# A change to a kernel

A Trainium2 kernel in raw Bass. Each change is traced through the code before it is run; then its result is given, and at the end why.

## The kernel

This version passes the check below. Parts that the changes do not touch are left out, as marked.

~~~python
from contextlib import ExitStack
import concourse.bass as bass
from concourse import mybir
F32 = mybir.dt.float32
F32R = mybir.dt.float32r
BF16 = mybir.dt.bfloat16
I32 = mybir.dt.int32
ALU = mybir.AluOpType
ACT = mybir.ActivationFunctionType
AX_X = mybir.AxisListType.X
P = 128
EPS = 1e-5
# ... lines 13 to 21 left out
def build(nc, t, out):
    NB, S, D = t["x"].shape
    DI = t["L0_attn_W_out"].shape[0]
    NH = t["L0_attn_D"].shape[0]
    TAPS, _, CC = t["L0_attn_conv_w"].shape
    NS = (CC - DI) // 2
    NPAIR = NB // 2
    assert (S, D, DI, NH, TAPS, NS) == (P, P, 2 * P, 2, 4, 64)
# ... lines 30 to 34 left out
    with ExitStack() as ctx:
        own = [ctx]
        def sb(name, shape, dt=F32):
            return own[-1].enter_context(nc.sbuf_tensor(name, shape, dt))
        def sem(name):
            return ctx.enter_context(nc.semaphore(name))
        def sem2(name):
            return [sem(name + "0"), sem(name + "1")]
        bank = [ctx.enter_context(nc.psum_tensor(f"bank{i}", [P, 512], F32)) for i in range(8)]
        ident = sb("ident", [P, P])
        x_nat = sb("x_nat", [P, NB, D])
        minus_half = sb("minus_half", [P, 2])
        eps_pool = sb("eps_pool", [P, 2])
        spare_pool = sb("spare_pool", [1, 1])
        spare_dve = sb("spare_dve", [1, 1])
        xr = [[sb(f"xr{p}{j}", [P, D]) for j in range(2)] for p in range(2)]
# ... lines 51 to 56 left out
        TOPK = 2
        TOKENS = NB * S
        CAP = TOKENS + P
        WIDE = D + 2
        rw_nat = sb("rw_nat", [NE, D])
        rw_T = sb("rw_T", [P, NE])
        before = sb("before", [P, P], BF16)
# ... lines 64 to 67 left out
        place = sb("place", [P, NB, TOPK])
        row = [[sb(f"row{p}{k}", [P, 2, WIDE]) for k in range(TOPK)] for p in range(2)]
# ... lines 70 to 75 left out
        top_f = [sb(f"top_f{p}", [P, 2, TOPK]) for p in range(2)]
        hot = [sb(f"hot{p}", [P, 2, TOPK, NE]) for p in range(2)]
        both = [sb(f"both{p}", [P, 2, NE], BF16) for p in range(2)]
        pos = [sb(f"pos{p}", [P, 2, NE]) for p in range(2)]
        picked = [sb(f"picked{p}", [P, 2, TOPK, NE]) for p in range(2)]
        slot_f = [sb(f"slot_f{p}", [P, 2 * TOPK]) for p in range(2)]
        slot_i = [sb(f"slot_i{p}", [P, 2 * TOPK], I32) for p in range(2)]
# ... lines 83 to 90 left out
        after = sb("after", [P, P], F32R)
# ... lines 92 to 101 left out
        w_out = sb("w_out", [P, NH, D])
# ... lines 103 to 128 left out
        pr = [[sb(f"pr{p}{j}", [P, D]) for j in range(2)] for p in range(2)]
# ... lines 130 to 136 left out
        wx_nat = {k: sb(f"{k}_nat", [P, D]) for k in ("wq", "wk", "wv", "wo")}
        wx_T = {k: sb(f"{k}_T", [P, D]) for k in ("wq", "wk", "wv", "wo")}
# ... lines 139 to 141 left out
        a_in = [sb(f"a_in{p}", [P, 2, 2, D]) for p in range(2)]
# ... lines 143 to 166 left out
        NTILE = TOKENS * TOPK // P + NE - 1
# ... lines 168 to 171 left out
        parts = nc.dram_tensor("parts", (TOKENS * TOPK + 2 * NE * P, D), F32, kind="Internal").ap()
        tile_no = sb("tile_no", [P, 1])
        ntile = sb("ntile", [P, NE])
        sums = [sb(f"sums{i}", [P, 4 + NE]) for i in range(4)]
        e_part = sb("e_part", [P, NE])
        coef = sb("coef", [P, NE])
        passed = sb("passed", [P, NE])
        passed_c = sb("passed_c", [P, NE])
        tile_e = sb("tile_e", [P, 1])
        tile_r = sb("tile_r", [P, 1])
        tile_rc = sb("tile_rc", [P, 2])
        tile_tab = sb("tile_tab", [1, 2, P], I32)
        tile_row, tile_col = tile_tab[:, 0, :], tile_tab[:, 1, :]
        experts_ws = ExitStack()
        own.append(experts_ws)
        w_rest = sb("w_rest", [P, NE - 2, 3, FC, P])
        w_nat += [[w_rest[:, b, k, :, :] for k in range(3)] for b in range(NE - 2)]
        w_all = sb("w_all", [P, 3, NE * F])
        xs_in = [sb(f"xs_in{q}", [P, WIDE]) for q in range(DEPTH)]
        w_place = [sb(f"w_place{q}", [P, 2]) for q in range(DEPTH)]
        half_x = [sb(f"half_x{q}", [P, D]) for q in range(DEPTH)]
        xeT = [sb(f"xeT{q}", [P, P]) for q in range(DEPTH)]
        w_now = [sb(f"w_now{q}", [P, 2, F]) for q in range(DEPTH)]
        sg = [sb(f"sg{q}", [P, F]) for q in range(2)]
        hid = [sb(f"hid{q}", [P, F]) for q in range(2)]
        y_out = [sb(f"y_out{q}", [P, D]) for q in range(DEPTH)]
        part_i = [sb(f"part_i{q}", [P, 1], I32) for q in range(DEPTH)]
        experts_ws.close()
        own.pop()
# ... lines 201 to 210 stand in the diff
        f_o = [sb(f"f_o{q}", [P, 4, D]) for q in range(NQ)]
        s_w = sem("weights_loaded")
        s_win, s_cb, s_cw = sem("w_in_loaded"), sem("conv_bias_loaded"), sem("conv_weights_loaded")
        s_xl = f_ld = [sem(f"x_or_parts_loaded{g}") for g in range(NB // 4)]
        s_pool = sem("pool_consts")
        s_prep = sem("dve_prep")
        s_xtr = sem("x_transposed")
        s_xT = sem("xT_ready")
        s_dtps = sem("dt_psum")
        s_dt = sem("dt_ready")
        s_dtx = sem("dt_exp")
        split_hi, split_lo = sem("split_hi"), sem("split_lo")
        bc_ps, z_ps, x_ps = sem("bc_ps"), sem("z_ps"), sem2("x_ps")
        t_bc_r, z_ev, t_x_r = sem("t_bc_r"), sem("z_ev"), sem2("t_x_r")
        bc_gated, x_gated, xdt_r = sem("bc_gated"), sem2("x_gated"), sem2("xdt_r")
        ua_r, sg_ps, e_r = sem2("ua_r"), sem2("sg_ps"), sem2("e_r")
        w_raw, w_r = sem2("w_raw"), sem2("w_r")
        y_ps, y_r, sq_r = sem2("y_ps"), sem2("y_r"), sem2("sq_r")
        o_ps, o_ev, sq_added = sem2("o_ps"), sem2("o_ev"), sem2("sq_added")
        rg_r = sem("rg_r")
        ln_x, ln_s, ln_v, ln_r, ln_d = sem("ln_x"), sem("ln_s"), sem("ln_v"), sem("ln_r"), sem("ln_done")
        ln_e = sem("ln_e")
        s_wx = sem("attn_weights_loaded")
        s_wT = sem("attn_weights_T")
        s_wTr = sem("attn_weights_T_ready")
        a_ld = sem2("a_loaded")
        tr_ps, aT_r, qk_ps, qa_r, q_st, v_ps, v_r = (sem(n) for n in ("tr_ps", "aT_r", "qk_ps", "qa_r", "q_split", "v_ps", "v_r"))
        scr_w, st_ld = sem2("scratch_written"), [sem2(f"stack_loaded{p}") for p in range(2)]
        s_ps, red = sem2("s_ps"), sem("red")
        nm_s, nmT_ps, nmT_r, max_ld = sem("nm_split"), sem("nmT_ps"), sem("nmT_r"), sem2("max_rows_loaded")
        t_ps, p_r, pv_ps = sem("t_ps"), sem("p_r"), sem("pv_ps")
        lnz, inv_r, an_r, o2_ps = (sem(n) for n in ("ln_of_sum", "inv_r", "an_r", "o2_ps"))
        spare_w = sem("spare_written")
        early_done = sem("early_phases_done")
        c3, rw_ld = sem("consts3"), sem("rw_loaded")
        pad_w = sem("pad_rows_written")
        row_c, r_tr, r_T, r_lg = sem("row_copied"), sem("r_tr"), sem("r_T"), sem("r_logits")
        rt, r_ex, r_cnt, r_slot, sc_d = sem("rt_chain"), sem("r_ex"), sem("r_cnt"), sem("r_slot"), sem2("scattered")
        tab, tab_ps = sem("table_chain"), sem("table_turned")
        wn_ld = [sem(f"expert_loaded{b}") for b in range(2)] + [sem("other_experts_loaded")]
        wn_tr, wn_taken = sem("wn_tr"), [sem(f"wn_taken{k}") for k in range(3)]
        xs_ld = [sem(f"xs_loaded{q}") for q in range(DEPTH)]
        m_tr, m_x, m_place, m_g, m_u = (sem(n) for n in ("m_tr", "m_x", "m_place", "m_g", "m_u"))
# ... lines 254 to 260 stand in the diff
            eng.drain().then_inc(early_done, 1)
            eng.wait_ge(early_done, 5)
        turned = ((bank[1], bank[2], bank[3]), (bank[4], bank[5], bank[6]))
        C0 = D
        def wait(eng, s, v):
            if not isinstance(v, int) or v > 0:
                eng.wait_ge(s, v)
        rest_of_qk = qk_rest[:, :, :].rearrange("p a (j s) -> p (a j) s", s=S)
        def part_of_qk(p, i):
            return qk_part[p][:, :, :, i, :].rearrange("p a j s -> p (a j) s")
        def wait_apart(eng, s, v, written=0):
            eng.wait_ge(s, v)
            if eng is nc.gpsimd:
                wait(eng, spare_w, written)
                nc.gpsimd.tensor_tensor(spare_pool[:, :], minus_half[0:1, 0:1], minus_half[0:1, 0:1], ALU.add).then_inc(spare_w, 1)
            else:
                nc.vector.memset(spare_dve[:, :], 0.0)
        def tiles(eng, *steps):
            def rounds(turn):
                for u in range(DEPTH):
                    for step, ahead in steps:
                        i = turn * DEPTH + u + ahead
                        if not isinstance(turn, int) or 0 <= i < NTILE:
                            step(i, (u + ahead) % DEPTH, turn + (u + ahead) // DEPTH)
            rounds(-1)
            rounds(0)
            with eng.Fori(1, ROUNDS - 1) as turn:
                rounds(turn)
            rounds(ROUNDS - 1)
            rounds(ROUNDS)
        def rounds_of_pairs(eng, half, turn_first):
            def a_round(n, p, turn):
                for j in range(2):
                    half(n, p, turn, j, lambda k: not isinstance(n, int) or 0 <= n + k < NPAIR)
            for n in range(-1, 4):
                a_round(n, n % 2, n // 2)
            with eng.Fori(2, NPAIR // 2 - 1) as i:
                a_round(i * 2, 0, i)
                a_round(i * 2 + 1, 1, i)
            for n in range(NPAIR - 2, NPAIR):
                a_round(n, n % 2, n // 2)
            turn_first()
            last_half(half, 0)
        def last_half(half, i):
            n = NPAIR + i // 2
            half(n, n % 2, n // 2, i % 2, lambda k: 0 <= n + k < NPAIR)
        def pair_at(n, p, turn, k):
            return n + k, (p + k) % 2, turn + (p + k) // 2
        def pairs(eng, body):
            body(0, 0, True, True, 0)
            body(1, 1, True, True, 0)
            with eng.Fori(1, NPAIR // 2 - 1) as i:
                body(i * 2, 0, True, True, i)
                body(i * 2 + 1, 1, True, True, i)
# ... lines 315 to 321 stand in the diff
                sp.dma_start(x_nat[:, 4 * g:4 * g + 4, :], x_rows[:, 4 * g:4 * g + 4, :]).then_inc(s_xl[g], 16)
            load_x(0)
            sp.dma_start(w_in[:, :], t["L0_attn_W_in"]).then_inc(s_win, 16)
            sp.dma_start(cb[:, :], t["L0_attn_conv_b"][None, :].to_broadcast([P, CC])).then_inc(s_cb, 16)
            load_x(1)
            load_x(2)
            sp.dma_start(cw[:, :, :].rearrange("p k c -> p (k c)"),
                         t["L0_attn_conv_w"].rearrange("k a c -> a (k c)").to_broadcast([P, TAPS * CC])).then_inc(s_cw, 16)
            for g in range(3, NB // 4):
                load_x(g)
            for k in ("wq", "wk", "wv", "wo"):
                sp.dma_start(wx_nat[k][:, :], t["L0_xattn_" + k]).then_inc(s_wx, 16)
            sp.dma_start(rw_nat[:, :], t["L0_ffn_router_w"]).then_inc(rw_ld, 16)
            sp.wait_ge(c3, C2N)
            for e in range(NE):
                sp.dma_start(slots[e * CAP:(e + 1) * CAP, :].rearrange("(b p) w -> p b w", p=P),
                             pad_rows[:, e:e + 1, :].to_broadcast([P, CAP // P, WIDE])).then_inc(pad_w, 16)
            sp.dma_start(slots[PAD_ROW:PAD_ROW + NE * P, :].rearrange("(b p) w -> p b w", p=P), pad_rows[:, NE:2 * NE, :]).then_inc(pad_w, 16)
            def load_a(n, p):
                if isinstance(n, int):
                    sp.wait_ge(ln_d, min(n + 1, NPAIR))
                if not isinstance(n, int) or n >= 2:
                    sp.wait_ge(tr_ps, n - 1)
                sp.dma_start(a_in[p][:, 0, :, :], x_nat[:, bass.ds(n * 2, 2), :]).then_inc(a_ld[p], 16)
                sp.dma_start(a_in[p][:, 1, :, :], ctx_rows[:, bass.ds(n * 2, 2), :]).then_inc(a_ld[p], 16)
            def spread(n, p, k):
                sp.wait_ge(q_st, 3 * n + 3)
                if isinstance(n, int) and n < 2:
                    ones_beside(p)
                w = scr[p]
                sp.dma_start(w[0, 0:2 * NPART, :, :].rearrange("i r s -> r i s"),
                             qk_part[p][:, 0, :, :, :].rearrange("r j i s -> r (j i) s")).then_inc(scr_w[p], 16)
                for j in range(2):
                    for slot, parts_ in ((0, NPART), (NPART, 2)):
                        sp.dma_start(w[1, 5 * j + slot:5 * j + slot + parts_, :, :].rearrange("i r s -> r i s"),
                                     qk_part[p][:, 1, j, 0:parts_, :]).then_inc(scr_w[p], 16)
                sp.wait_ge(scr_w[p], k * 80 + 80)
            def restack(n, p, j):
                if not isinstance(n, int) or n >= 2:
                    sp.wait_ge(t_ps, 8 * n - 12 + 4 * j)
                for s_ in range(NPART):
                    for a, first in ((0, NPART * j), (1, 5 * j + s_)):
                        sp.dma_start(stack[p][a][24 * s_:24 * s_ + 24, j, :, :],
                                     scr[p][a, first:first + NPART, :, :].rearrange("i (d h) s -> (i d) h s", h=HEADS)).then_inc(st_ld[p][j], 16)
            def ones_beside(p):
                sp.dma_start(stack[p][1][KROWS:KROWS + NMAX, :, :, :].rearrange("r j h s -> r (j h) s"),
                             ones_rows[0:NMAX, None, 0:S].to_broadcast([NMAX, 2 * HEADS, S])).then_inc(max_ld[p], 16)
# ... lines 369 to 379 left out
            def load_weight(e, k):
                src = srcs[k][bass.ds(e, 1), :, :] if not isinstance(e, int) else srcs[k][e:e + 1, :, :]
                src = src.rearrange("e (c f) d -> f (e c) d" if k < 2 else "e h (c f) -> h (e c) f", c=FC)
                if isinstance(e, int):
                    sp.dma_start(w_nat[e][k][:, :, :], src).then_inc(wn_ld[e], 16)
                else:
                    sp.dma_start(w_rest[:, bass.ds(e - 2, 1), k, :, :].rearrange("p e c f -> p (e c) f"), src).then_inc(wn_ld[2], 16)
# ... lines 387 to 389 left out
            sp.wait_ge(ln_d, NPAIR)
            with sp.Fori(1, NPAIR // 2 - 1) as i:
# ... lines 392 to 399 left out
            hand_over(sp)
            sp.wait_ge(tab, TABN)
            cols, rows_at = {}, {}
            def find_places(i, q, turn):
                if q == 0:
                    for table, most, to in ((tile_col, (NE - 1) * F, cols), (tile_row, PAD_ROW + (NE - 1) * P, rows_at)):
                        _, got = nc.values_load_multi_w_load_instructions(
                            table[0:1, bass.ds(i, DEPTH)], engines=[mybir.EngineType.SP], min_val=0, max_val=most,
                            skip_runtime_bounds_check_because="the table holds columns and rows of tiles in these bounds")
                        for k in range(DEPTH):
                            to[k] = got[k]
                    if isinstance(i, int) and i == 0:
                        for k in range(3):
                            sp.wait_ge(wn_taken[k], NE)
            def load_tile(i, q, turn):
                wait(sp, m_u, i - DEPTH + 1)
                wait(sp, m_place, i - DEPTH + 1)
                wait(sp, m_half, i - DEPTH + 1)
                sp.dma_start(w_now[q][:, :, :], w_all[:, 0:2, bass.ds(cols[q], F)]).then_inc(xs_ld[q], 16)
                if isinstance(i, int) and i == 0:
                    for k in range(2):
                        sp.wait_ge(sc_d[k], 16 * 4 * NPAIR // 2)
                sp.dma_start(xs_in[q][:, :], slots[bass.ds(rows_at[q], P), :]).then_inc(xs_ld[q], 16)
            tiles(sp, (find_places, 0), (load_tile, 0))
            for q in range(DEPTH):
                sp.wait_ge(p_sc[q], 16 * len(range(q, NTILE, DEPTH)))
            by_token = parts[0:TOKENS * TOPK, :].rearrange("(k g s m) d -> s k g m d", k=TOPK, s=P, m=4)
            def load_y(g):
                for k in range(TOPK):
                    sp.dma_start(y_in[g % NQ][:, k, :, :], by_token[:, k, g, :, :]).then_inc(f_ld[g % NQ], 16)
            for g in range(NG):
# ... lines 431 to 436 stand in the diff
        def _(pool):
            written = [0]
            def const(tile, fills, value):
                if written[0]:
                    pool.wait_ge(s_pool, written[0])
                nc.gpsimd.memset(tile, value).then_inc(s_pool, 1)
                for op, base, pattern, cm, fill in fills:
                    written[0] += 1
                    pool.wait_ge(s_pool, written[0])
                    nc.gpsimd.affine_select(out=tile, in_=tile, compare_op=op, fill=fill, base=base,
                                            pattern=pattern, channel_multiplier=cm).then_inc(s_pool, 1)
                written[0] += 1
            const(ident_bf[:, :], [(ALU.not_equal, 0, [[-1, P]], 1, 1.0)], 0.0)
            const(ident[:, :], [(ALU.not_equal, 0, [[-1, P]], 1, 1.0)], 0.0)
            const(after_f[:, :], [(ALU.is_gt, 0, [[-1, P]], 1, 0.0)], 1.0)
            const(upto[:, :, :], [(ALU.is_ge, 0, [[0, 2 * NH], [1, P]], -1, 0.0)], 1.0)
            const(future[:, :, :], [(ALU.is_gt, 0, [[0, NH], [-1, P]], 1, 0.0)], NEG)
            const(ones_f[:, :], [], 1.0)
            const(ones_rows[:, :], [], 1.0)
            for p in range(2):
                const(xh[p][:, :, :].bitcast(F32), [], 0.0)
                const(xl[p][:, :, :].bitcast(F32), [], 0.0)
            const(minus_half[:, :], [], -0.5)
            const(eps_pool[:, :], [], EPS)
            assert written[0] == POOL1, written[0]
            for j in range(2):
                const(nm_part[j][:, :, :], [], 0.0)
            const(ones_pad[:, :], [], 0.0)
# ... lines 465 to 485 left out
            const3(nc.gpsimd.iota(place[:, :, :], pattern=[[S, NB], [TOKENS, TOPK]], base=0, channel_multiplier=1, allow_small_or_imprecise_dtypes=True))
            const3(nc.gpsimd.memset(pad_rows[:, :, 0:D + 1], 0.0))
            const3(nc.gpsimd.iota(pad_rows[:, :, D + 1], pattern=[[P, 2 * NE]], base=TOKENS * TOPK, channel_multiplier=1, allow_small_or_imprecise_dtypes=True))
            assert made[0] == C2N
            def ua_step(n, j):
                wait(pool, sg_ps[j], n)
                parts_now = dt_parts[:, bass.ds(n * 2 + j, 1), :, :].bitcast(F32).rearrange("p b i h -> p (b i h)")
                nc.gpsimd.tensor_tensor(ua[j][:, :, :, :].rearrange("p i h s -> p (i h) s"), upto[:, :, :],
                                        parts_now[:, :, None].to_broadcast([P, 2 * NH, S]), ALU.mult).then_inc(ua_r[j], 1)
            def skip_step(n, j):
                pool.wait_ge(w_raw[j], n + 1)
                nc.gpsimd.tensor_tensor(w_sb[j][:, :, :], w_sb[j][:, :, :], d_diag[:, :, :],
                                        ALU.add).then_inc(w_r[j], 1)
# ... lines 499 to 502 left out
            def sum_heads(n, j):
                pool.wait_ge(sq_r[j], n + 1)
                wait(pool, o_ps[j], n)
                nc.gpsimd.tensor_tensor(sq_sum[j][:, :], sq_sb[j][:, 0, :], sq_sb[j][:, 1, :], ALU.add).then_inc(sq_added[j], 1)
# ... lines 507 to 509 left out
            def ln_rstd(n, p, base):
                pool.wait_ge(ln_v, (n + base) * 2 + 2)
                nc.gpsimd.tensor_tensor(v_eps[p][:, :], mv[p][:, :, 1], eps_pool[:, :], ALU.add).then_inc(ln_e, 1)
# ... lines 513 to 535 left out
            def half(n, p, turn, j, has):
                if j == 1 and has(-1):
                    ln_rstd(n - 1, 1 - p, NPAIR)
                if j == 1 and has(-2):
                    for b in range(2):
                        for k in range(TOPK):
# ... lines 542 to 560 left out
        def _(pe):
            def keep_busy(number):
                for _ in range(number):
                    pe.matmul(bank[7][:, :], ident_bf[:, :], ident_bf[:, None, :].to_broadcast([P, 4, P]), start=True, stop=True)
# ... lines 565 to 567 left out
            for g in range(NB // 4):
                keep_busy({0: 0, 3: 6}.get(g, 1))
# ... lines 570 to 572 left out
                for k in range(4):
                    last = pe.transpose(bank[g % 2][:, k * P:(k + 1) * P], x_nat[:, 4 * g + k, :], ident[:, :])
# ... lines 575 to 581 left out
            for k, name in enumerate(("wq", "wk", "wv", "wo")):
                last = pe.transpose(bank[4][:, k * P:(k + 1) * P], wx_nat[name][:, :], ident[:, :])
            last.then_inc(s_wT, 4)
            pe.wait_ge(rw_ld, 16)
            pe.transpose(bank[5][:, 0:NE], rw_nat[:, :], ident[0:NE, 0:NE]).then_inc(s_wT, 1)
            pe.wait_ge(s_prep, PREP_FRONT)
            pe.wait_ge(s_pool, POOL1)
            def front_tr(n, p, k):
# ... lines 590 to 594 left out
                for a in range(2):
                    for j in range(2):
                        last = pe.transpose(bank[0][:, (2 * a + j) * P:(2 * a + j + 1) * P], a_in[p][:, a, j, :], ident[:, :])
# ... lines 598 to 662 left out
            def oo(n, p, j):
# ... lines 664 to 668 left out
                for h in range(NH):
                    pe.matmul(bank[7][:, 0:D], y_sb[j][:, h, :], w_out[:, h, :], start=(h == 0), stop=(h == 1))
                pe.wait_ge(sq_added[j], n + 1)
                pe.matmul(bank[7][:, D:D + 1], sq_sum[j][:, :], ones_f[:, :], start=True, stop=True).then_inc(o_ps[j], 1)
# ... lines 673 to 749 left out
            def out_proj(n, j):
# ... lines 751 to 755 left out
                pe.matmul(bank[7][:, 0:D], att[j][:, :], wx_T["wo"][:, :], start=True, stop=True).then_inc(o2_ps, 1)
            pe.wait_ge(s_wTr, 4)
            pe.wait_ge(s_pool, POOLN)
            def turn_x2(n, p):
                pe.wait_ge(row_c, n + 1)
                wait(pe, v_r, n + 3 if not isinstance(n, int) else min(n + 3, NPAIR))
                for j in range(2):
                    last = pe.transpose(bank[0][:, j * P:(j + 1) * P], row[p][0][:, j, 0:D], ident[:, :])
# ... lines 764 to 817 left out
            def turn_expert(e):
                pe.wait_ge(wn_ld[min(e, 2)], 48 if e < 2 else 48 * (NE - 2))
                for k in range(3):
# ... lines 821 to 823 left out
                    for c in range(FC):
                        last = pe.transpose(turned[e % 2][k][:, c * P:(c + 1) * P], w_nat[e][k][:, c, :], ident[:, :])
                    last.then_inc(wn_tr, 1)
            def turn_table():
                pe.wait_ge(tab, TABN - 1)
                for i in range(2):
                    last = pe.transpose(bank[0][0:1, 2 * P + i * P:3 * P + i * P], tile_rc[:, i:i + 1], ident[:, :])
# ... lines 831 to 840 left out
            pe.wait_ge(tab, TABN)
            def turn_tile(i, q, turn):
                pe.wait_ge(xs_ld[q], turn * 32 + 32)
                wait(pe, m_x, i)
                pe.transpose(bank[0][:, 0:P], xs_in[q][:, 0:D], ident[:, :]).then_inc(m_tr, 1)
            cols = {}
            def find_cols(i, q, turn):
                if q % 2 == 0:
                    first = i - 1 if not isinstance(i, int) or i else 0
                    number = 2 if not isinstance(i, int) or i else 1
                    _, got = nc.values_load_multi_w_load_instructions(
                        tile_col[0:1, bass.ds(first, number)], engines=[mybir.EngineType.PE], min_val=0, max_val=(NE - 1) * F,
                        skip_runtime_bounds_check_because="the table holds min(expert, NE - 1) * F")
                    for k in range(number):
                        cols[k - number + 2] = got[k]
            def gate_up(i, q, turn):
                pe.wait_ge(m_x, i + 1)
                for k, b, s_, free in ((0, bank[1], m_g, m_sg), (1, bank[2], m_u, m_hid)):
                    wait(pe, free, i)
                    for c in range(FC):
                        last = pe.matmul(b[:, c * P:(c + 1) * P], w_now[q][:, k, c * P:(c + 1) * P], xeT[q][:, :], start=True, stop=True)
                    last.then_inc(s_, 1)
            def down(i, q, turn):
                mine = w_all[:, 2:3, bass.ds(cols[1 - q % 2], F)]
                pe.wait_ge(m_hid, i + 1)
                wait(pe, m_y, i)
                for c in range(FC):
                    last = pe.matmul(bank[4][:, 0:D], hid[q % 2][:, c * P:(c + 1) * P], mine[:, 0, c * P:(c + 1) * P],
# ... lines 869 to 878 stand in the diff
            nc.scalar.preload_act_table_set("natural_log_exp_and_others")
            for dst, name in ((a_log, "A_log"), (dt_bias, "dt_bias"), (d_skip, "D")):
                act.dma_start(dst[:, :], t["L0_attn_" + name][None, :].to_broadcast([P, NH])).then_inc(s_w, 16)
            act.dma_start(w_out[:, :, :], t["L0_attn_W_out"].rearrange("(h p) e -> p h e", p=P)).then_inc(s_w, 16)
            with nc.allow_non_contiguous_dma(reason="256 scales, once"):
                act.dma_start(nscale[:, :], t["L0_attn_norm_scale"].rearrange("(h p) -> p h", p=P)).then_inc(s_w, 16)
            for g in range(NB // 4):
                act.wait_ge(s_xtr, g + 1)
                nc.scalar.activation(xT[:, 4 * g:4 * g + 4, :], bank[g % 2][:, :].rearrange("p (b s) -> p b s", b=4),
                                     ACT.Copy).then_inc(s_xT, 1)
            act.wait_ge(s_w, 16 * 5)
            nc.scalar.activation(a_neg[:, :], a_log[:, :], ACT.Exp)
            def hi(n, p):
                if not isinstance(n, int) or n >= 2:
                    act.wait_ge(x_ps[1], n - 1)
                nc.scalar.activation(xh[p][:, :, TAPS - 1:TAPS - 1 + S], xT[:, bass.ds(n * 2, 2), :], ACT.Copy).then_inc(split_hi, 1)
            act.wait_ge(s_pool, POOL1)
            hi(0, 0)
            hi(1, 1)
            act.wait_ge(s_dt, 1)
            nc.scalar.activation(dt_e[:, :, :], dt_v[:, :, :], ACT.Abs).then_inc(s_dtx, 1)
            act.wait_ge(s_dtx, 1)
            nc.scalar.activation(dt_e[:, :, :], dt_e[:, :, :], ACT.Exp, scale=-1.0).then_inc(s_dtx, 1)
            act.wait_ge(s_dtx, 2)
            nc.scalar.activation(dt_e[:, :, :], dt_e[:, :, :], ACT.Ln, bias=1.0).then_inc(s_dtx, 1)
            nc.scalar.preload_act_table_set("exp_and_others")
            def tanh_bc(n):
                act.wait_ge(bc_ps, n + 1)
# ... lines 907 to 1019 left out
            def copy_row(n, p, turn):
                act.wait_ge(ln_d, NPAIR + n + 1)
                wait(act, sc_d[p], turn * 64)
                for k in range(TOPK):
                    nc.scalar.activation(row[p][k][:, :, 0:D], x_nat[:, bass.ds(n * 2, 2), :], ACT.Copy)
                    last = nc.scalar.activation(row[p][k][:, :, D + 1], place[:, bass.ds(n * 2, 2), k], ACT.Copy)
# ... lines 1026 to 1063 left out
                    act.wait_ge(wn_tr, e * 3 + k + 1)
                    if e == 1 and k == 1:
                        act.wait_ge(wn_taken[k], 1)
                    nc.scalar.activation(w_all[:, k, e * F:(e + 1) * F], turned[e % 2][k][:, :], ACT.Copy).then_inc(wn_taken[k], 1)
            rounds_of_pairs(act, half, lambda: turn_expert(0))
            hand_over(act)
            last_half(half, 1)
            turn_expert(1, (0,))
            last_half(half, 2)
            turn_expert(1, (1, 2))
            turn_expert(2, (0,))
            last_half(half, 3)
            turn_expert(2, (1, 2))
            turn_expert(3, (0, 1, 2))
            nc.scalar.preload_act_table_set("silu_and_others")
            for e in range(4, NE):
                turn_expert(e)
            def turn_copy(i, q, turn):
                act.wait_ge(m_tr, i + 1)
                wait(act, m_u, i - DEPTH + 1)
                wait(act, m_y, i - DEPTH + 1)
                nc.scalar.activation(xeT[q][:, :], bank[0][:, 0:P], ACT.Copy).then_inc(m_x, 1)
                nc.scalar.activation(half_x[q][:, :], xs_in[q][:, 0:D], ACT.Copy, scale=0.5).then_inc(m_half, 1)
            def silu(i, q, turn):
                act.wait_ge(m_g, i + 1)
                wait(act, m_hid, i - 1)
                nc.scalar.activation(sg[q % 2][:, :], bank[1][:, :], ACT.Silu).then_inc(m_sg, 1)
            tiles(act, (turn_copy, 1), (silu, 0))
# ... lines 1092 to 1102 stand in the diff
            for g in range(NG):
                rstd(g)
                if g:
                    normalise_out(g - 1)
            normalise_out(NG - 1)
        @block.vector
        def _(dve):
            made = [0]
            def prep(ins):
                made[0] += 1
                ins.then_inc(s_prep, 1)
                dve.wait_ge(s_prep, made[0])
            dve.wait_ge(s_win, 16)
            prep(nc.vector.tensor_copy(wz_h[:, :], w_in[:, 0:DI]))
            prep(nc.vector.tensor_tensor(wz_l[:, :], w_in[:, 0:DI], wz_h[:, :].bitcast(F32), ALU.subtract))
            dve.wait_ge(s_cb, 16)
            prep(nc.vector.tensor_copy(cb_part[0][:, :], cb[:, :]))
            prep(nc.vector.tensor_tensor(cb_rest[:, :], cb[:, :], cb_part[0][:, :], ALU.subtract))
            prep(nc.vector.tensor_copy(cb_part[1][:, :], cb_rest[:, :]))
            prep(nc.vector.tensor_tensor(cb_part[2][:, :], cb_rest[:, :], cb_part[1][:, :], ALU.subtract))
            dve.wait_ge(s_pool, 10)
            prep(nc.vector.tensor_scalar(cb_rows[:, :], cb_part[0][:, :], ident[:, 0:1], None, ALU.mult))
            for i in (1, 2):
                prep(nc.vector.scalar_tensor_tensor(out=cb_rows[:, :], in0=cb_part[i][:, :], scalar=ident[:, i:i + 1],
                                                    in1=cb_rows[:, :], op0=ALU.mult, op1=ALU.add))
            dve.wait_ge(s_cw, 16)
            for k in range(TAPS):
                prep(nc.vector.tensor_tensor(wconv[:, k, :], cw[:, k, :], w_in[:, ZX:ZX + CC], ALU.mult))
# ... lines 1131 to 1146 left out
            nc.vector.tensor_tensor(dt_v[:, :, :], bank[6][:, 0:NB * NH].rearrange("p (b h) -> p b h", h=NH),
                                    dt_bias[:, None, :].to_broadcast([P, NB, NH]), ALU.add).then_inc(s_dt, 1)
            for h in range(NH):
                prep(nc.vector.tensor_scalar(w_out[:, h, :], w_out[:, h, :], nscale[:, h:h + 1], None, ALU.mult))
                prep(nc.vector.tensor_scalar(d_diag[:, h, :], ident[:, :], d_skip[:, h:h + 1], None, ALU.mult))
            assert made[0] == PREP, made[0]
            dve.wait_ge(s_dtx, 3)
            nc.vector.scalar_tensor_tensor(out=dt_v[:, :, :], in0=dt_v[:, :, :], scalar=0.0, in1=dt_e[:, :, :],
                                           op0=ALU.max, op1=ALU.add).then_inc(s_dt, 1)
            dve.wait_ge(s_dt, 2)
            nc.vector.tensor_scalar(dt_half[:, :, :], dt_v[:, :, :], 0.5, None, ALU.mult).then_inc(s_dt, 1)
            nc.vector.scalar_tensor_tensor(out=dt_a[:, :, :], in0=dt_v[:, :, :], scalar=-1.0,
                                           in1=a_neg[:, None, :].to_broadcast([P, NB, NH]), op0=ALU.mult,
                                           op1=ALU.mult).then_inc(s_dt, 1)
# ... lines 1161 to 1164 left out
            def gate_bc(n, p):
# ... lines 1166 to 1168 left out
                for half, dst in ((0, b_sb[p][0:NS, :]), (NS, c_sb[p][0:NS, :])):
                    last = nc.vector.scalar_tensor_tensor(out=dst, in0=t_bc[half:half + NS, :], scalar=1.0,
                                                          in1=bank[0][half:half + NS, 0:2 * S], op0=ALU.add, op1=ALU.mult)
                last.then_inc(bc_gated, 1)
            def gate_x(n, j):
                dve.wait_ge(t_x_r[j], n + 1)
                wait(dve, xdt_r[j], n)
                nc.vector.scalar_tensor_tensor(out=x_s[j][:, :], in0=t_x[j][:, :], scalar=1.0, in1=bank[2 + j][:, 0:DI],
                                               op0=ALU.add, op1=ALU.mult).then_inc(x_gated[j], 1)
            def w_step(n, j):
                dve.wait_ge(e_r[j], n + 1)
                wait(dve, y_ps[j], n)
                nc.vector.scalar_tensor_tensor(out=w_sb[j][:, :, :], in0=e_sb[j][:, :, :], scalar=0.25,
                                               in1=bank[4 + j][:, None, 0:S].to_broadcast([P, NH, S]),
                                               op0=ALU.mult, op1=ALU.mult).then_inc(w_raw[j], 1)
            def y_step(n, p, j):
# ... lines 1185 to 1188 left out
                nc.vector.tensor_tensor(y_sb[j][:, :, :], z_sb[p][:, :, j * S:(j + 1) * S],
                                        bank[6][:, 0:NH * S].rearrange("p (h s) -> p h s", h=NH), ALU.mult).then_inc(y_r[j], 1)
            def o_step(n, p, j):
                dve.wait_ge(o_ps[j], n + 1)
                nc.vector.tensor_copy(pr[p][j][:, :], bank[7][:, 0:D])
                nc.vector.tensor_scalar(ss_eps[p][:, j:j + 1], bank[7][:, D:D + 1], EPS, None, ALU.add).then_inc(o_ev[j], 1)
# ... lines 1195 to 1201 left out
            def ln_first(n, p):
                dve.wait_ge(rg_r, n + 1)
                for j in range(2):
                    nc.vector.scalar_tensor_tensor(out=xr[p][j][:, None, :], in0=pr[p][j][:, None, :], scalar=r_gate[p][:, j:j + 1],
                                                   in1=x_nat[:, bass.ds(n * 2 + j, 1), :], op0=ALU.mult, op1=ALU.add).then_inc(ln_x, 1)
            def ln_norm(n, p, base):
                dve.wait_ge(ln_r, n + base + 1)
                for j in range(2):
                    last = nc.vector.tensor_scalar(x_nat[:, bass.ds(n * 2 + j, 1), :], xr[p][j][:, None, :], mv[p][:, j, 0:1],
                                                   r_ln[p][:, j:j + 1], ALU.subtract, ALU.mult)
# ... lines 1212 to 1262 left out
            def split_max(n, j):
                m = n * 2 + j
                dve.wait_ge(red, m * 4 + 4)
                nc.vector.tensor_scalar(nm_part[j][:, 0, :], mx[j][:, :], -1.0, None, ALU.mult).then_inc(nm_s, 1)
                dve.wait_ge(nm_s, m * 2 + 1)
                nc.vector.scalar_tensor_tensor(out=nm_part[j][:, 1, :], in0=mx[j][:, :], scalar=-1.0, in1=nm_part[j][:, 0, :],
                                               op0=ALU.mult, op1=ALU.subtract).then_inc(nm_s, 1)
            def normalise(n, j):
# ... lines 1271 to 1273 left out
                nc.vector.tensor_tensor(att[j][:, :], bank[6][:, 0:P], inv[j][:, :], ALU.mult).then_inc(an_r, 1)
            def residual(n, p, j):
                m = n * 2 + j
                dve.wait_ge(o2_ps, m + 1)
                nc.vector.tensor_tensor(xr[p][j][:, None, :], x_nat[:, bass.ds(m, 1), :], bank[7][:, None, 0:D], ALU.add).then_inc(ln_x, 1)
# ... lines 1279 to 1287 left out
            def route_top(n, p):
# ... lines 1289 to 1292 left out
                link(n, 4, nc.vector.tensor_tensor(ex[p][:, :, 0:NE], lg[p][:, :, :], top[p][:, :, 0:1].to_broadcast([P, 2, NE]), ALU.subtract))
                link(n, 5, nc.vector.tensor_tensor(ex[p][:, :, NE], top[p][:, :, 1], top[p][:, :, 0], ALU.subtract))
            def route_hot(n, p):
                link(n, 6, nc.vector.tensor_copy(top_f[p][:, :, :], top_i[p][:, :, 0:TOPK]))
                link(n, 7, nc.vector.tensor_tensor(hot[p][:, :, :, :].rearrange("p b k e -> p (b k) e"),
                                                   top_f[p][:, :, :].rearrange("p b k -> p (b k)")[:, :, None].to_broadcast([P, 2 * TOPK, NE]),
                                                   iota_e[:, None, :].to_broadcast([P, 2 * TOPK, NE]), ALU.is_equal))
                link(n, 8, nc.vector.tensor_tensor(both[p][:, :, :], hot[p][:, :, 0, :], hot[p][:, :, 1, :], ALU.add))
            def route_count(n, p):
                dve.wait_ge(r_cnt, n + 1)
                link(n, 9, nc.vector.tensor_tensor(pos[p][:, :, :], bank[7][:, C0:C0 + 2 * NE].rearrange("p (b e) -> p b e", e=NE),
                                                   base[:, None, :].to_broadcast([P, 2, NE]), ALU.add))
                link(n, 10, nc.vector.tensor_tensor(base[:, :], bank[7][:, C0 + 2 * NE:C0 + 3 * NE], base[:, :], ALU.add))
            def route_rows(n, p, turn):
                link(n, 11, nc.vector.tensor_tensor(picked[p][:, :, :, :], hot[p][:, :, :, :],
                                                    pos[p][:, :, None, :].to_broadcast([P, 2, TOPK, NE]), ALU.mult))
                link(n, 12, nc.vector.tensor_reduce(slot_f[p][:, :], picked[p][:, :, :, :].rearrange("p b k e -> p (b k) e"), AX_X, ALU.add))
                dve.wait_ge(r_ex, n + 1)
                link(n, 13, nc.vector.tensor_reduce(esum[p][:, :], ex[p][:, :, 0:NE], AX_X, ALU.add))
                wait(dve, sc_d[p], turn * 64)
                link(n, 14, nc.vector.reciprocal(row[p][0][:, :, D], esum[p][:, :]))
                link(n, 15, nc.vector.tensor_tensor(row[p][1][:, :, D], row[p][0][:, :, D], ex[p][:, :, NE], ALU.mult))
# ... lines 1315 to 1362 left out
            nc.vector.tensor_scalar(e_part[:, :], e_base[:, :], -1.0 / P, (P - 1) / (2.0 * P), ALU.mult, ALU.add).then_inc(tab, 1)
# ... lines 1364 to 1374 left out
            link(nc.vector.scalar_tensor_tensor(out=ntile[:, :], in0=base[:, :], scalar=1.0 / P, in1=e_part[:, :], op0=ALU.mult, op1=ALU.add))
            link(nc.vector.tensor_scalar(sums[0][:, 4:4 + NE], ntile[:, :], ROUND, ROUND, ALU.add, ALU.subtract))
            for i, by in enumerate((1, 2, 4)):
                link(nc.vector.tensor_tensor(sums[i + 1][:, 4:4 + NE], sums[i][:, 4:4 + NE], sums[i][:, 4 - by:4 - by + NE], ALU.add))
            link(nc.vector.tensor_scalar(coef[:, :], sums[0][:, 4:4 + NE], -float(P), float(CAP), ALU.mult, ALU.add))
            link(nc.vector.tensor_tensor(passed[:, :], sums[3][:, 4:4 + NE], tile_no[:, 0:1].to_broadcast([P, NE]), ALU.is_le))
            link(nc.vector.tensor_reduce(tile_e[:, :], passed[:, :], AX_X, ALU.add))
            link(nc.vector.tensor_tensor(passed_c[:, :], passed[:, :], coef[:, :], ALU.mult))
            link(nc.vector.tensor_reduce(tile_r[:, :], passed_c[:, :], AX_X, ALU.add))
            link(nc.vector.scalar_tensor_tensor(out=tile_rc[:, 0:1], in0=tile_no[:, :], scalar=float(P), in1=tile_r[:, :],
                                                op0=ALU.mult, op1=ALU.add))
            link(nc.vector.tensor_scalar(tile_rc[:, 1:2], tile_e[:, :], float(NE - 1), float(F), ALU.min, ALU.mult))
            assert at[0] == TABN - 1, at
            dve.wait_ge(tab_ps, 1)
            nc.vector.tensor_copy(tile_tab[:, :, :].rearrange("o i t -> o (i t)"), bank[0][0:1, 2 * P:4 * P]).then_inc(tab, 1)
            for e in range(4, NE):
                turn_expert(e)
            def keep_place(i, q, turn):
                dve.wait_ge(m_x, i + 1)
                wait(dve, m_y, i - DEPTH + 1)
                nc.vector.tensor_copy(w_place[q][:, :], xs_in[q][:, D:D + 2]).then_inc(m_place, 1)
            def mul_up(i, q, turn):
                dve.wait_ge(m_sg, i + 1)
                dve.wait_ge(m_u, i + 1)
                wait(dve, m_o, i - 1)
                nc.vector.tensor_tensor(hid[q % 2][:, :], sg[q % 2][:, :], bank[2][:, :], ALU.mult).then_inc(m_hid, 1)
            def scale_out(i, q, turn):
                dve.wait_ge(m_o, i + 1)
                dve.wait_ge(m_half, i + 1)
                wait(dve, p_sc[q], turn * 16)
                nc.vector.tensor_copy(part_i[q][:, :], w_place[q][:, 1:2])
                nc.vector.scalar_tensor_tensor(out=y_out[q][:, :], in0=bank[4][:, 0:D], scalar=w_place[q][:, 0:1],
                                               in1=half_x[q][:, :], op0=ALU.mult, op1=ALU.add).then_inc(m_y, 1)
            tiles(dve, (keep_place, 1), (mul_up, 0), (scale_out, -1))
# ... lines 1409 to 1415 stand in the diff
                dve.wait_ge(f_pe, g + 1)
                for b in range(4):
                    last = nc.vector.bn_stats(f_st[q][:, b, :], summed(g, b))
# ... lines 1419 to 1437 stand in the diff
                if g + 1 < NG:
                    add_parts(g + 1)
                moments_end(g)
                if g:
                    shift(g - 1)
            shift(NG - 1)
_INS = ["x", "ctx_1024", "L0_attn_W_in", "L0_attn_conv_w", "L0_attn_conv_b", "L0_attn_dt_bias", "L0_attn_A_log",
        "L0_attn_D", "L0_attn_norm_scale", "L0_attn_W_out", "L0_xattn_wq", "L0_xattn_wk", "L0_xattn_wv", "L0_xattn_wo",
        "L0_ffn_router_w", "L0_ffn_gate_w", "L0_ffn_up_w", "L0_ffn_down_w"]
def kernel(**inputs):
    import numpy as _np
    import concourse.bacc as _bacc
    from concourse import mybir as _mybir
    from concourse.bass_utils import run_bass_kernel_spmd as _run
    nc = _bacc.Bacc("TRN2", target_bir_lowering=False, num_devices=1)
    arrays, aps = {}, {}
    for name in _INS:
        a = _np.ascontiguousarray(inputs[name])
        arrays[f"in_{name}_dram"] = a
        aps[name] = nc.dram_tensor(f"in_{name}_dram", a.shape, _mybir.dt.from_np(a.dtype), kind="ExternalInput").ap()
    out = nc.dram_tensor("out_0_dram", inputs["x"].shape, _mybir.dt.float32, kind="ExternalOutput").ap()
    build(nc, aps, out)
    r = _run(nc, [arrays], core_ids=[0])
    return r.results[0]["out_0_dram"]
~~~

## The check

Each version is built for the chip and then run in the instruction-level simulator with its race detector on. The run must end, and the outputs must be finite and agree with the reference within bounds. A version can fail by a data race, a semaphore race, a deadlock, NaN or inf, wrong values, a read of memory that it has not written, or a refusal by the build. The simulator fills memory that was never written with NaN and refuses most reads of bytes that still belong to an earlier tile.

## Change 1, to the kernel above

~~~diff
--- before.py
+++ after.py
@@ -201,10 +201,9 @@
         NG = NB // 4
         NQ = NG
         y_in = [sb(f"y_in{q}", [P, TOPK, 4, D]) for q in range(NQ)]
-        fin = [sb(f"fin{q}", [P, 2, D]) for q in range(NQ)]
+        fin = [sb(f"fin{q}", [P, 1, D]) for q in range(NQ)]
         f_st = [sb(f"f_st{q}", [P, 4, 6]) for q in range(NQ)]
         f_mv = [sb(f"f_mv{q}", [P, 4, 2]) for q in range(NQ)]
-        f_ve = [sb(f"f_ve{q}", [P, 4]) for q in range(NQ)]
         f_r = [sb(f"f_r{q}", [P, 4]) for q in range(NQ)]
         f_s = [sb(f"f_s{q}", [P, 4]) for q in range(NQ)]
         f_b = [sb(f"f_b{q}", [P, 4]) for q in range(NQ)]
@@ -254,7 +253,8 @@
         m_sg, m_hid, m_o, m_y, m_half = (sem(n) for n in ("m_sg", "m_hid", "m_o", "m_y", "m_half"))
         p_sc = [sem(f"parts_scattered{q}") for q in range(DEPTH)]
         assert NQ == NB // 4
-        f_mom, f_pe, f_rc = sem("f_moments"), sem("f_summed_by_pe"), sem("f_inverted")
+        f_mom, f_pe, f_rc, f_nv = sem("f_moments"), sem("f_summed_by_pe"), sem("f_inverted"), sem("f_normalised_by_dve")
+        by_dve = {3: (3,), 7: (2, 3)}
         f_c, f_v, f_rr, f_bb, f_n, f_w = sem("f_summed"), sem("f_v"), sem("f_rr"), sem("f_bb"), sem("f_n"), sem("f_written")
         block = ctx.enter_context(nc.Block())
         def hand_over(eng):
@@ -315,7 +315,7 @@
             body(NPAIR - 2, 0, True, False, NPAIR // 2 - 1)
             body(NPAIR - 1, 1, False, False, NPAIR // 2 - 1)
         def summed(g, b):
-            return bank[g][:, b * D:(b + 1) * D] if b < 2 else fin[g % NQ][:, b - 2, :]
+            return bank[g][:, b * D:(b + 1) * D] if b < 3 else fin[g % NQ][:, 0, :]
         @block.sync
         def _(sp):
             def load_x(g):
@@ -431,6 +431,8 @@
                 load_y(g)
             for g in range(NG):
                 sp.wait_ge(f_n, g + 1)
+                if g in by_dve:
+                    sp.wait_ge(f_nv, sorted(by_dve).index(g) + 1)
                 sp.dma_start(out_rows[:, g, :, :], f_o[g % NQ][:, :, :]).then_inc(f_w, 16)
             sp.wait_ge(f_w, 16 * NG)
         @block.gpsimd
@@ -869,10 +871,12 @@
                                      start=(c == 0), stop=(c == FC - 1))
                 last.then_inc(m_o, 1)
             tiles(pe, (turn_tile, 1), (gate_up, 0), (find_cols, 0), (down, -1))
+            for _ in range(6):
+                pe.matmul(bank[7][:, :], ident[:, :], ident[:, None, :].to_broadcast([P, 4, P]), start=True, stop=True)
             for g in range(NG):
                 pe.wait_ge(f_ld[g % NQ], 16 + 32)
                 for k in range(TOPK):
-                    last = pe.matmul(bank[g][:, 0:2 * D], ident[:, :], y_in[g % NQ][:, k, 0:2, :], start=(k == 0), stop=(k == TOPK - 1))
+                    last = pe.matmul(bank[g][:, 0:3 * D], ident[:, :], y_in[g % NQ][:, k, 0:3, :], start=(k == 0), stop=(k == TOPK - 1))
                 last.then_inc(f_pe, 1)
         @block.scalar
         def _(act):
@@ -1092,11 +1096,11 @@
             nc.scalar.preload_act_table_set("sqrt_and_others")
             def rstd(g):
                 act.wait_ge(f_v, g + 1)
-                nc.scalar.activation(f_s[g % NQ][:, :], f_ve[g % NQ][:, :], ACT.Sqrt).then_inc(f_rr, 1)
+                nc.scalar.activation(f_s[g % NQ][:, :], f_mv[g % NQ][:, :, 1], ACT.Sqrt, bias=eps_pool[:, 0:1]).then_inc(f_rr, 1)
             def normalise_out(g):
                 q = g % NQ
                 act.wait_ge(f_bb, g + 1)
-                for b in range(4):
+                for b in range(4 - len(by_dve.get(g, ()))):
                     last = nc.scalar.activation(f_o[q][:, b, :], summed(g, b), ACT.Identity, bias=f_b[q][:, b:b + 1],
                                                 scale=f_r[q][:, b:b + 1])
                 last.then_inc(f_n, 1)
@@ -1409,7 +1413,7 @@
             def add_parts(g):
                 q = g % NQ
                 dve.wait_ge(f_ld[q], 16 + 32)
-                nc.vector.tensor_tensor(fin[q][:, :, :], y_in[q][:, 0, 2:4, :], y_in[q][:, 1, 2:4, :], ALU.add).then_inc(f_c, 1)
+                nc.vector.tensor_tensor(fin[q][:, :, :], y_in[q][:, 0, 3:4, :], y_in[q][:, 1, 3:4, :], ALU.add).then_inc(f_c, 1)
             def moments(g):
                 q = g % NQ
                 dve.wait_ge(f_c, g + 1)
@@ -1419,19 +1423,24 @@
                 last.then_inc(f_mom, 1)
             def moments_end(g):
                 q = g % NQ
-                dve.wait_ge(f_mom, 2 * g + 1)
+                dve.wait_ge(f_mom, g + 1)
                 for b in range(4):
                     last = nc.vector.bn_aggr(f_mv[q][:, b, :], f_st[q][:, b, :])
-                last.then_inc(f_mom, 1)
-                dve.wait_ge(f_mom, 2 * g + 2)
-                nc.vector.tensor_scalar(f_ve[q][:, :], f_mv[q][:, :, 1], EPS, None, ALU.add).then_inc(f_v, 1)
+                last.then_inc(f_v, 1)
             def shift(g):
                 q = g % NQ
                 dve.wait_ge(f_rr, g + 1)
+                dve.wait_ge(f_v, g + 1)
                 nc.vector.reciprocal(f_r[q][:, :], f_s[q][:, :]).then_inc(f_rc, 1)
                 dve.wait_ge(f_rc, g + 1)
                 nc.vector.scalar_tensor_tensor(out=f_b[q][:, :], in0=f_mv[q][:, :, 0], scalar=-1.0, in1=f_r[q][:, :],
                                                op0=ALU.mult, op1=ALU.mult).then_inc(f_bb, 1)
+                if g in by_dve:
+                    dve.wait_ge(f_bb, g + 1)
+                    for b in by_dve[g]:
+                        last = nc.vector.tensor_scalar(f_o[q][:, b, :], summed(g, b), f_r[q][:, b:b + 1], f_b[q][:, b:b + 1],
+                                                       ALU.mult, ALU.add)
+                    last.then_inc(f_nv, 1)
             add_parts(0)
             for g in range(NG):
                 moments(g)
~~~

### Trace

1. Hunks in order.
- `fin` shrinks from `[P, 2, D]` to `[P, 1, D]`, and `f_ve` disappears.
- Semaphore `f_nv` and `by_dve = {3: (3,), 7: (2, 3)}` are added.
- `summed`: blocks 0..2 are in `bank[g]`, block 3 is in `fin`.
- SP waits on `f_nv` for g = 3 and 7.
- PE gains six fp32 matmuls into `bank[7]`, and the sum matmul widens to `0:3 * D`.
- ACT's `rstd` reads `f_mv[..., 1]` with bias `eps_pool`. `normalise_out` skips the DVE's blocks.
- DVE: `add_parts` covers block 3 only, `moments_end` increments `f_v` directly, and `shift` waits on `f_v` and normalises some blocks.

2. Sizes. Eight banks are indexed by `bank[g]` and key 7 exists in `by_dve`, so the trace takes NG = 8. The sum matmul has 384 fp32 columns, 1536 bytes, inside a 2 KiB bank. Its moving operand is `y_in[...][:, k, 0:3, :]`, 3 × 128 = 384 elements, which agrees. `add_parts` gives `[P, 1, D]` from two `3:4` slices, which also agrees. Blocks 0, 1, 2 come from PE and block 3 from DVE, so all four are written.

3. Does anything still use `f_ve` or `fin[..., 1, :]`? The printed users are changed: `rstd` takes `f_mv`, `summed` takes `fin[:, 0, :]`. No printed stale use remains.

4. Space and reuse. `fin` loses 512 bytes per q, so the total falls. The final buffers reuse the closed expert region, and the addresses after `fin` move down. With F = 512 and NE = 8 (inferred), `w_rest` takes 36864 bytes and `w_all` 49152. `y_in` takes 32768 and `fin` 4096, so the small tiles and `f_o` land in `w_all`. Can DVE's new write to `f_o[3]` meet an old reader of `w_all`? It follows `dve.wait_ge(f_ld[q], 16 + 32)`. SP issues that load after `sp.wait_ge(p_sc[q], ...)`, hence after the last `m_y`. The last `w_now` copy was awaited by PE through `xs_ld`, and the last `down` comes before `m_o`, then `m_y`. The chain covers both readers.

5. PE warm-up. Who last read `bank[7]`? DVE's `residual` and `route_count` read it before the table chain, whose end PE awaited with `pe.wait_ge(tab, TABN)`. Any hidden ACT read precedes `turn_copy` in ACT's strict FIFO, and PE has waited on `m_x` for every tile. The tile phase prints banks 0, 1, 2 and 4 only. `ident` was awaited through `s_pool`. The warm-up results in columns `0:3 * D` are overwritten by g = 7 with `start=(k == 0)`, the rest is not read, and PE matmuls complete in order.

6. Wider writes at g = 0. The last ACT read of `bank[0]` is before `m_x` = NTILE, awaited in `gate_up`. For g = 4, the last DVE read of `bank[4]` is before `m_y`, then the scatter, `p_sc` and `f_ld[4]`. Those stay ordered.

7. `f_mom` by hand. `moments(0)` makes it 1, and `moments_end(0)` waits for 1. The second increment and the `2 * g` waits went together. At g = 3 the count is 4 and the wait 4; at g = 7 it is 8 and 8. No wait is unsatisfied.

8. `f_v`. The last of four `bn_aggr` increments it, and VectorE is FIFO, so the others precede it. ACT `rstd(g)` waits `g + 1`. In `shift(g - 1)` DVE waits `f_v >= g`, already reached after `moments_end(g)`. `shift(7)` waits 8, also reached. `f_mv` read by the new Sqrt is thus finished.

9. Bias `eps_pool[:, 0:1]`: written by `const(eps_pool[:, :], [], EPS)` before the `assert written[0] == POOL1`. ACT has executed `act.wait_ge(s_pool, POOL1)`. It holds EPS in a `[P, 1]` fp32 form, so sqrt(var + EPS) keeps the old value. This operand is legal for an ACTIVATE.

10. SP waits. g = 3 waits `f_nv >= 1`, g = 7 waits 2. DVE increments once in `shift(3)` and once in `shift(7)`. `f_n` still counts one per g, since the ACT loop makes 3 blocks at g = 3 and 2 at g = 7. Neither deadlock nor an early store follows.

11. New DVE operands: `f_r` is covered by `f_rc`, `f_b` by the added `dve.wait_ge(f_bb, g + 1)`. multiply then add equals Identity with scale and bias. `f_o[q]` blocks written by DVE and ACT are disjoint.

12. Bank access at g = 3. DVE does b = 3, which `summed` places in `fin[3]`, an SBUF tile. ACT reads `bank[3]` for b = 0, 1, 2. DVE meanwhile reads no `bank[3]`. Clean.

13. Bank access at g = 7. DVE does b = 2 first: `summed(7, 2)` is `bank[7][:, 256:384]`, because `b < 3`. ACT's `normalise_out(7)` does b = 0 and 1: `bank[7][:, 0:128]` and `[:, 128:256]`. Is one held behind the other? ACT waits `f_bb >= 8`; DVE waits `f_bb >= 8` too. The same increment releases both. DVE never waits for `f_n`, and ACT never waits for `f_nv`. Both touch all four quadrants of bank 7 with nothing between them.

14. Do two reads count? The Trainium skill's PSUM page says a ScalarE read against a VectorE read of one bank and quadrant raises the collision error, disjoint columns included, and returns wrong data. In the old version, ACT's normalisation of bank 7 came with no later DVE read of that bank. `bn_stats` of bank 7 precedes `f_mom`, `f_v` and `f_bb`. The added b = 2 read is thus a new unordered pair. Whether the detector reports read against read is not stated.

15. Weighing. Counts, shapes, bias and buffer reuse close. The one fault is the joint read of `bank[7]` by ACT and DVE after `f_bb` reaches 8, with nothing to order the two. The forecast is a PSUM bank conflict, with doubt about a detector that might overlook two reads.

Verdict before the run: it fails with a data race (chance of passing: 42 in 100).

### Result

The version failed with a data race.

~~~text
PsumBankConflict: PSUM bank conflict (core 0): Activation READ(bank7) and the earlier DVE READ(bank7) both use PSUM bank 7, partitions 0-31, and nothing orders them: the earlier instruction is DVE instruction #1501 and engine Activation is only synchronized with DVE instructions through #1500.
Prior Instruction I-7111 : DVE TensorScalarPtr wait:S[f_bb]>=8 out=[dt.float32@f_o7_set+256:[[512, 128], [1, 128]]] in=[dt.float32@bank7_set+256:[[512, 128], [1, 128]], dt.float32@f_r7_set+2:[[4, 128], [1, 1]], dt.float32@f_b7_set+2:[[4, 128], [1, 1]]] op0=AluOpType.mult reverse0=False op1=AluOpType.add reverse1=False apply_transpose=False is_tensor_scalar_addr=False is_scalar_tensor_tensor=False is_tensor_tensor_scan=False negate_second_output=False 
Current Instruction I-5435 : ACT Activation wait:S[f_bb]>=8 out=[dt.float32@f_o7_set:[[512, 128], [1, 128]]] in=[dt.float32@bank7_set:[[512, 128], [1, 128]], dt.float32@f_b7_set:[[4, 128], [1, 1]], dt.float32@f_r7_set:[[4, 128], [1, 1]], 0] func=ActivationFunctionType.Identity 
~~~

## Trying a fix

Steps 13 and 14 found it: DVE #1501 reads `bank7_set+256`, Activation reads `bank7_set`, and Activation is synchronized with DVE only through #1500. A repair must order the two readers; a DVE wait on `f_n` before block 2, with block 3 first, keeps the split.

~~~diff
--- before.py
+++ after.py
@@ -255,5 +255,5 @@
         assert NQ == NB // 4
         f_mom, f_pe, f_rc, f_nv = sem("f_moments"), sem("f_summed_by_pe"), sem("f_inverted"), sem("f_normalised_by_dve")
-        by_dve = {3: (3,), 7: (2, 3)}
+        by_dve = {3: (3,), 7: (3, 2)}
         f_c, f_v, f_rr, f_bb, f_n, f_w = sem("f_summed"), sem("f_v"), sem("f_rr"), sem("f_bb"), sem("f_n"), sem("f_written")
         block = ctx.enter_context(nc.Block())
@@ -1439,4 +1439,6 @@
                     dve.wait_ge(f_bb, g + 1)
                     for b in by_dve[g]:
+                        if b < 3:
+                            dve.wait_ge(f_n, g + 1)
                         last = nc.vector.tensor_scalar(f_o[q][:, b, :], summed(g, b), f_r[q][:, b:b + 1], f_b[q][:, b:b + 1],
                                                        ALU.mult, ALU.add)
~~~

At g = 7 DVE takes block 3 from `fin`, then waits `f_n` >= 8, which ACT reaches after its reads of blocks 0 and 1. No ACT read of bank 7 follows. ACT never waits on `f_nv`, and `f_bb` is already 8, so no cycle forms. Counts stay the same, and block 2, now the last, carries the `f_nv` increment. The remaining risk is a second fault in the final phase that the stop concealed. Chance of passing: 91 in 100.

The patched version passed the check.

The run confirms that ordering the two bank 7 readers lets the version pass; the patched version was not run on a chip. The patch cures the fault: `dve.wait_ge(f_n, g + 1)` puts block 2 after ACT's reads. It gives up the overlap of block 2 with ACT's two blocks. An ACT wait on `f_nv` before its reads at g = 7, in place of the DVE wait, would also order the two readers; with both waits each engine would wait for the other. Ordering is not the only repair, though the try says that one must order them: with `7: (3,)` in `by_dve`, ACT would keep block 2 and DVE would not read bank 7 in that stage. The ACT wait was not run. The swapped block order was not tested alone.

## Why change 1 failed

Two engines may not access one PSUM bank and quadrant at once, and two reads count. The rule comes from the message and the Trainium skill's PSUM page. Before the change ACT alone normalised the banks, and `f_bb` ordered those reads after the DVE's `bn_stats`.

On a chip, overlapping reads would raise the collision error and return mostly wrong data. This kernel's chip behaviour is not run.

The trace in hindsight. The forecast was right, and by the real cause. Steps 13 and 14 decided it, and both hold. The result settles the open doubt of step 14, "Whether the detector reports read against read is not stated": it does. The patched version passed, so no second fault showed behind the first. Step 4 rested on inferred values of F and NE, steps 4 and 6 on the left-out lines that scatter the parts after `m_y`, and step 5 partly on left-out ACT lines.

To carry over. When part of an elementwise stage moves between ScalarE and VectorE, resolve each moved block to its PSUM bank and check that the other engine's accesses to that bank and quadrant are ordered with it, even if both only read disjoint columns.
